# A change to a kernel

A Trainium2 kernel in raw Bass. Each change is traced through the code before it is run; then its result is given, and at the end why.

## The inputs

From the reference program:

~~~python
kernel_name = 'mk_adj_preln_d4_adj_r2_af1c97'
~~~

The reference program's inputs, by name, type and shape:

~~~text
x: float32 [1354, 256]
adj: float32 [1354, 1354]
L0_gnn_weight: float32 [256, 256]
L0_gnn_learnable_diag_1: float32 [256]
L0_gnn_bias: float32 [256]
L1_gnn_W_sa: float32 [256, 256]
L1_gnn_a_sa: float32 [1, 512]
L1_gnn_W_gcnb: float32 [256, 256]
L1_gnn_b_gcnb: float32 [256]
L1_gnn_Wa: float32 [1, 512]
L1_gnn_ba: float32 [1]
L1_gnn_Wb: float32 [1, 512]
L1_gnn_bb: float32 [1]
L2_gnn_W_stack: float32 [2, 256, 512]
L3_gnn_W1: float32 [256, 64]
L3_gnn_W2: float32 [64, 64]
L3_gnn_W3: float32 [256, 64]
L3_gnn_U1: float32 [2, 256, 256]
L3_gnn_U2: float32 [2, 256, 256]
L3_gnn_U3: float32 [2, 256, 256]
L3_gnn_gamma: float32 [256]
L3_gnn_beta: float32 [256]
~~~

## The kernel

This version passes the check below. Parts that the changes do not touch are left out, as marked.

~~~python
from contextlib import ExitStack
import concourse.bass as bass
from concourse import mybir
F32 = mybir.dt.float32
F32R = mybir.dt.float32r
U32 = mybir.dt.uint32
ALU = mybir.AluOpType
ACT = mybir.ActivationFunctionType
AX = mybir.AxisListType
P = 128
N = 1354
NT = -(-N // P)
NP = NT * P
D = 256
KB = D // P
BANK = 512
CHUNKS = [(c, min(BANK, N - c)) for c in range(0, N, BANK)]
LN_EPS = 1e-5
SLOPE = 0.01
P_NUC = 0.9
RT = 4
PIECES = [(0, 4), (4, 8), (8, NT)]
BASE_BITS = 0x38000000
TOP_BIT = 26
SEARCH_BITS = 27
COARSE_BITS = {"A0": 5, "A1": 8}
ACT_TILES = 4
T_BANKS = 5
T_FIRST = 2
# ... lines 30 to 36 stand in the diff
MSK = {name: NT * k for k, name in enumerate(["L1a", "L2a", "L2b"])}
KEEP = {name: NT * k for k, name in enumerate(["A0", "A1"])}
WPREP = {name: k + 1 for k, name in enumerate(["L0", "L1", "L1r", "L2a", "L2b", "L3q", "L3a"])}
NORM = {name: k + 1 for k, name in enumerate(["L0", "L1", "L2", "L3", "end"])}
def wait(eng, sem, value):
    if isinstance(value, int) and value <= 0:
        return
    eng.wait_ge(sem, value)
def pipeline(eng, *steps, peel=3, first=0, ring=2):
    def turn(t, place, static):
        for lag, step in steps:
            if static and not 0 <= t - lag < NT:
                continue
            step(t - lag, (place - lag) % ring)
    for t in range(first, peel):
        turn(t, t % ring, True)
    if peel < NT:
        assert (NT - peel) % ring == 0
        with eng.Fori(peel, NT - ring + 1, ring) as t:
            for k in range(ring):
                turn(t + k, (peel + k) % ring, False)
    for t in range(NT, NT + max(lag for lag, _ in steps)):
        turn(t, t % ring, True)
def later(step, first):
    def rest(t, place):
        if not isinstance(t, int) or t >= first:
            step(t, place)
# ... lines 64 to 67 left out
def build(nc, x, adjT, w0, d0, b0, w_sa, a_sa, w_gc, b_gc, wa, ba, wb, bb, w_l2, w1, w2, w3, u1, u2, u3, gamma,
          beta, out):
    with ExitStack() as ctx:
        def sb(name, shape, dt=F32, at=ctx):
            return at.enter_context(nc.sbuf_tensor(name, shape, dt))
        def sem(name):
            return ctx.enter_context(nc.semaphore(name))
        X = sb("x_rows", [P, NT, D])
        H = sb("h_rows", [P, NT, D])
        Y = sb("y_rows", [P, NT, D])
        with ExitStack() as whole:
            F1 = sb("feat1", [P, NT, D + 3], F32, whole)
# ... lines 80 to 82 left out
        FH = sb("feat_hi", [P, NT, D + 2], F32R)
        FL = sb("feat_lo", [P, NT, D + 2], F32R)
# ... lines 85 to 90 left out
        SH = sb("strip_hi_buf", [P, 2, NT, P], F32R)
        SL = sb("strip_lo_buf", [P, 2, NT, P], F32R)
# ... lines 93 to 109 left out
        nmax, zsum, rz, rowsum, rrow, colsum, rcol = (small[:, k, :] for k in range(7))
# ... lines 111 to 124 left out
        hT_H = SH[:, 0, 0:KB * RT, :].rearrange("p (k r) i -> p k r i", k=KB)
        hT_L = SL[:, 0, 0:KB * RT, :].rearrange("p (k r) i -> p k r i", k=KB)
        rows_in = TMP[:, 0:RT * D].rearrange("p (r d) -> p r d", r=RT)
        raw = TMP[:, 0:KB * 520].rearrange("p (k n) -> p k n", k=KB)
        strip = TMP[:, :].rearrange("p (j i) -> p j i", j=NT)
        expt = [Y[:, :, :].rearrange("p t d -> p (t d)")[:, b * NP:(b + 1) * NP] for b in range(2)]
        l1_strip = [*expt, L1S[:, 1, :]]
        with ExitStack() as scope:
            AT = sb("adj_t", [P, NT, NP], F32, scope)
# ... lines 134 to 167 left out
        SC = ctx.enter_context(nc.psum_tensor("scores", [P, 3 * BANK], F32))
        TP = ctx.enter_context(nc.psum_tensor("turned_ps", [P, 3 * BANK], F32))
        OUT = [ctx.enter_context(nc.psum_tensor(f"out{b}", [P, BANK], F32)) for b in range(2)]
        pbank = [[SC[:, 0:BANK], SC[:, BANK:2 * BANK], SC[:, 2 * BANK:]],
                 [OUT[0][:, :], OUT[1][:, :], TP[:, 2 * BANK:]]]
# ... lines 173 to 175 left out
        ld_adj, ld_small, ld_l1, ld_w, ld_late, stored = (sem(n) for n in (
            "ld_adj", "ld_small", "ld_l1", "ld_w", "ld_late", "stored"))
# ... lines 178 to 188 left out
        strip_hi, strip_lo = sem("strip_hi"), sem("strip_lo")
        gathered, gather_read = sem("gathered"), sem("gather_read")
# ... lines 191 to 205 left out
        col_sums = sem("col_sums")
        dve_done = sem("dve_done")
        fin, x_beta = sem("final_rows"), sem("x_plus_beta")
        dve_mid, dve_tail, dve_seq = (sem(n) for n in ("dve_mid", "dve_tail", "dve_seq"))
# ... lines 210 to 234 left out
        def cols(t):
            return bass.ds(t * P, P)
        @block.sync
        def _(sp):
# ... lines 239 to 244 left out
            for t in range(NT):
                sp.dma_start(AT[:, t, :], adjT[t * P:(t + 1) * P, :]).then_inc(ld_adj, 16)
# ... lines 247 to 250 left out
            sp.wait_ge(turned, PJ["L0"] + NT)
# ... lines 252 to 262 left out
            sp.wait_ge(strip_lo, STR["L2a"] + NT)
            sp.wait_ge(strip_hi, STR["L2a"] + NT)
            sp.dma_start(raw[:, :, 0:2 * D], w_rows(w_l2[1])).then_inc(ld_w, 16)
            sp.wait_ge(strip_lo, STR["L2b"] + NT)
            sp.wait_ge(strip_hi, STR["L2b"] + NT)
            sp.dma_start(raw[:, :, 128:192], w_rows(w3)).then_inc(ld_w, 16)
            sp.wait_ge(gather_read, GA["L2b"] + NT)
            sp.dma_start(gam[:, :], gamma.rearrange("(a n) -> a n", a=1).broadcast_to([P, D])).then_inc(ld_late, 16)
            sp.dma_start(bet[:, :], beta.rearrange("(a n) -> a n", a=1).broadcast_to([P, D])).then_inc(ld_late, 16)
            def adj_strips(read, tiles, place):
                for t in tiles:
                    for chain, tile in read(t):
                        sp.wait_ge(chain, tile)
                    sp.dma_start(ADJ[:, place(t) % 2, :, :],
                                 adjT[:, t * P:(t + 1) * P].rearrange("(j p) i -> p j i", p=P)
                                 ).then_inc(ld_strip[place(t) % 2], 16)
            def u_weights():
                for c, u in enumerate([u1[0], u2[0], u1[1], u2[1]]):
                    sp.dma_start(UW[:, :, c * D:(c + 1) * D], w_rows(u)).then_inc(ld_u, 16)
            sp.wait_ge(projected, PJ["L2b"] + NT)
# ... lines 283 to 286 left out
            sp.wait_ge(strip_turned, SCO["A0"] + NT)
# ... lines 288 to 292 left out
            for k, (t0, t1) in enumerate(PIECES):
# ... lines 294 to 301 left out
        for name, count in (("L0", 1), ("L1", 6), ("L1r", 2), ("L2a", 1), ("L2b", 1), ("L3q", 1), ("L3a", 2)):
# ... lines 303 to 305 left out
        def _(pool):
# ... lines 307 to 316 left out
            def stage_q(s0, kb, src_hi, src_lo, dst_hi, dst_lo):
                def step(t, b):
                    wait(pool, scored, s0 + t - 1)
                    pool.tensor_copy(dst_hi(b), src_hi[:, 0:kb, cols(t)])
                    pool.tensor_copy(dst_lo(b), src_lo[:, 0:kb, cols(t)]).then_inc(q_staged, 1)
# ... lines 322 to 326 left out
            for name in ("L2a", "L2b"):
                pool.wait_ge(proj_read, PJ[name] + NT)
                pool.wait_ge(proj_hi, PJ[name] + NT)
                pipeline(pool, (0, q_l2(SCO[name])))
            for name, pj in (("A0", "L3q"), ("A1", "L3a")):
                pool.wait_ge(proj_read, PJ[pj] + NT)
                pool.wait_ge(proj_hi, PJ[pj] + NT)
                pipeline(pool, (0, q_a(SCO[name])))
                if name == "A0":
# ... lines 336 to 338 left out
                    pool.tensor_tensor(X[:, :, :], X[:, :, :], bet[:, :].rearrange("p (a d) -> p a d", a=1).broadcast_to(
                        [P, NT, D]), ALU.add).then_inc(x_beta, 1)
        @block.scalar
        def _(act):
            def split_w(name, dst, src):
                act.wait_ge(raw_ready, WPREP[name])
                act.activation(dst, src, ACT.Copy).then_inc(w_hi, 1)
# ... lines 346 to 349 left out
            def stage_norm(p0):
                def step(t, r):
                    wait(act, turned, p0 + t - 3)
                    act.activation(rows_in[:, r:r + 1, :], X[:, bass.ds(t, 1), :], ACT.Relu,
                                   bias=nmr[:, bass.ds(t, 1)], scale=rstd[:, bass.ds(t, 1)]).then_inc(staged, 1)
                return step
            def stage_copy(p0, src):
                def step(t, r):
                    wait(act, turned, p0 + t - 3)
                    act.activation(rows_in[:, r:r + 1, :], src[:, bass.ds(t, 1), :], ACT.Copy).then_inc(staged, 1)
                return step
            def turn(p0):
                def step(t, r):
                    wait(act, turned, p0 + t + 1)
                    wait(act, projected, p0 + t - 2 - r % 2)
                    act.activation(hT_H[:, :, r, :], turned_bank(r % 2), ACT.Copy).then_inc(turn_hi, 1)
                return step
            def evac(p0, *parts):
                def step(t, r):
                    wait(act, projected, p0 + t + 1)
                    ins = None
                    for part in parts:
                        done = part(t, r)
                        ins = ins if done is None else done
                    ins.then_inc(proj_hi, 1)
                return step
            def project_rows(p0, stage, *parts, peel=7, before=()):
                pipeline(act, (2, turn(p0)), (0, stage), *before, (4, evac(p0, *parts)), peel=peel, ring=RT)
            def turned_part(dst, banks):
                def part(t, r):
                    for c, n, src, which in turned_products(t, r, banks):
                        ins = act.activation(dst(c, n)[:, which, :], src, ACT.Copy)
                    return ins if turned_products(t, r, banks) else None
                return part
            def copy_part(dst, bank, c0, n, scale=None):
                def part(t, r):
                    b = r % 2
                    if scale is None:
                        return act.activation(dst(t), pbank[b][bank][:, c0:c0 + n], ACT.Copy)
                    return act.activation(dst(t), pbank[b][bank][:, c0:c0 + n], ACT.Copy,
                                          scale=scale[:, bass.ds(t, 1)])
                return part
            def hi_of_tmp(name, src):
                def step(t, b):
                    wait(act, masked, MSK[name] + t + 1)
                    wait(act, gathered, GA[name] + t - 1)
                    act.activation(SH[:, b, :, :], jrows(src[b]), ACT.Copy).then_inc(strip_hi, 1)
                return step
            def exp_l2(s0):
                def step(t, b):
                    wait(act, maxed, s0 + t + 1)
                    wait(act, strip_turned, s0 + t - 1)
# ... lines 402 to 419 stand in the diff
                PJ["L1"], stage_norm(PJ["L1"]), copy_part(lambda t: F1[:, bass.ds(t, 1), 0:D + 2], 0, 0, D + 2),
                copy_part(lambda t: SLB[:, cols(t)], 2, 0, P))
            act.wait_ge(projected, PJ["L1"] + NT)
            act.wait_ge(proj_read, PJ["L1"] + NT)
            def z_l1(t):
                if t >= 3:
                    act.wait_ge(gathered, GAL1A[t - 3])
                z = jrows(l1_strip[t % 3])
                for j in range(NT):
                    ins = act.activation(z[:, j, :], SLB[:, cols(t)], ACT.Identity, bias=vab[:, j, 2:3])
                ins.then_inc(z_summed, 1)
            def exp_l1(t):
# ... lines 432 to 444 left out
            split_w("L2a", WH[:, :, 0:2 * D], raw[:, :, 0:2 * D])
            for t0, t1 in PIECES:
                act.wait_ge(gather_read, GAL1A[t1 - 1])
# ... lines 448 to 450 left out
            def norm_h(t, r=0):
                act.activation(H[:, bass.ds(t, 1), :], X[:, bass.ds(t, 1), :], ACT.Relu, bias=nmr[:, bass.ds(t, 1)],
                               scale=rstd[:, bass.ds(t, 1)]).then_inc(h_rows, 1)
            for name in ("L2a", "L2b"):
                if name == "L2b":
                    split_w("L2b", WH[:, :, 0:2 * D], raw[:, :, 0:2 * D])
                    act.wait_ge(gather_read, GA["L2a"] + NT)
                act.wait_ge(w_lo, WPREP[name])
                act.wait_ge(gathered, GA[name])
                project_rows(
                    PJ[name], stage_norm(PJ[name]) if name == "L2a" else stage_copy(PJ[name], H), copy_part(lambda t: FH[:, bass.ds(t, 1), 0:D], 0, 0, D),
                    turned_part(lambda c, n: TH[:, :, bass.ds(c, n)], 2),
                    before=[(1, norm_h)] if name == "L2a" else [])
                act.wait_ge(pads, 1)
                act.wait_ge(projected, PJ[name] + NT)
                pipeline(act, (0, exp_l2(SCO[name])), (1, hi_of_tmp(name, [TMP, TMP])))
            act.wait_ge(gathered, GA["L2b"] + NT)
            act.wait_ge(gather_read, GA["L2b"] + NT)
# ... lines 469 to 471 left out
            project_rows(
                PJ["L3q"], stage_norm(PJ["L3q"]), lambda t, r: act.activation(relu_sum[:, bass.ds(t, 1)], var[:, bass.ds(t, 1)], ACT.Copy),
                turned_part(lambda c, n: TQH[:, :, bass.ds(c, n)], 1), before=[(1, norm_h)])
            def exp_a(s0):
                def step(t, b):
                    wait(act, maxed, s0 + t + 1)
                    act.activation(E[:, bass.ds(t, 1), :], [SC, TP][b][:, 0:N], ACT.Exp, bias=nmax[:, bass.ds(t, 1)],
                                   accum_out=zsum[:, bass.ds(t, 1)]).then_inc(exped, 1)
                return step
            def coarse(name):
                out2 = UA[:, :, :].rearrange("p t d -> p (t d)")
                before = COARSE_BITS["A0"] if name == "A1" else 0
                with act.Fori(0, COARSE_BITS[name], 1) as i:
                    act.wait_ge(cand_ready, i + (before + 1))
                    for k in range(2 * ACT_TILES):
                        t = DVE_TILES + k // 2
                        if k >= 2:
                            act.wait_ge(act_step, i * (2 * ACT_TILES) + (before * 2 * ACT_TILES + k - 1))
                        act.activation(out2[:, (k % 2) * N:(k % 2 + 1) * N], E[:, t, :],
                                       [ACT.Relu, ACT.Sign][k % 2], bias=nudged[:, t:t + 1],
                                       accum_out=[relu_sum, sign_sum][k % 2][:, t:t + 1]).then_inc(act_step, 1)
            def strip_of_turned(name):
                def step(t, b):
                    wait(act, strip_turned, SCO[name] + t + 1)
                    wait(act, gathered, GA[name] + t - 1)
                    act.activation(ADJ[:, b, :, :], turned_a[b], ACT.Copy).then_inc(strip_hi, 1)
                return step
            def scale_s(t):
                act.wait_ge(s_gathered, min(t + 2 - t % 2, NT))
                act.activation(FG[:, t, 0:D], s_half(t), ACT.Copy, scale=rrow[:, t:t + 1])
                act.activation(FG[:, t, D:2 * D], s_half(t), ACT.Copy, scale=rcol[:, t:t + 1]).then_inc(s_scaled, 1)
            def scale_t(t):
# ... lines 504 to 506 left out
                act.activation(UR[:, t % 2, 0:D], t_bank(t)[:, 0:D], ACT.Copy, scale=rrow[:, t:t + 1])
                act.activation(UR[:, t % 2, D:2 * D], t_bank(t)[:, D:2 * D], ACT.Copy,
                               scale=rcol[:, t:t + 1]).then_inc(t_scaled, 1)
            def copy_t(t):
# ... lines 511 to 513 left out
                for b in range(2):
                    ins = act.activation(UT[:, t % 2, 2 * KB * b:2 * KB * (b + 1), :],
                                         OUT[b][:, :].rearrange("p (k i) -> p k i", k=2 * KB), ACT.Copy)
                ins.then_inc(t_copied, 1)
            def out_t(t):
                act.wait_ge(t_product, t + 1)
                act.activation(Y[:, t, :], t_z, ACT.Copy).then_inc(t_done, 1)
# ... lines 521 to 527 left out
            pipeline(act, (0, exp_a(SCO["A0"])))
            coarse("A0")
# ... lines 530 to 533 left out
            pipeline(act, (0, strip_of_turned("A0")))
            split_w("L3a", WH[:, :, 0:2 * D], raw[:, :, 0:2 * D])
            act.wait_ge(gather_read, GA["A0"] + NT)
            act.wait_ge(w_lo, WPREP["L3a"])
            project_rows(
                PJ["L3a"], stage_copy(PJ["L3a"], UA), copy_part(lambda t: H[:, bass.ds(t, 1), :], 0, D, D),
                turned_part(lambda c, n: TQH[:, :, bass.ds(c, n)], 1))
            pipeline(act, (0, exp_a(SCO["A1"])))
            coarse("A1")
            finish_t(T_FIRST, NT)
            act.wait_ge(projected, PJ["L3a"] + NT)
            pipeline(act, (0, strip_of_turned("A1")))
# ... lines 546 to 548 left out
            def last(t):
                act.activation(Y[:, bass.ds(t, 1), :], Y[:, bass.ds(t, 1), :], ACT.Identity,
                               bias=nmr[:, bass.ds(t, 1)], scale=rstd[:, bass.ds(t, 1)]).then_inc(fin_a, 1)
            each_tile(act, last)
        @block.tensor
        def _(pe):
            def turn(p0):
                def step(t, r):
                    b = r % 2
                    wait(pe, staged, p0 + t + 1)
                    wait(pe, turn_hi, p0 + t - 1)
                    wait(pe, turn_lo, p0 + t - 1)
                    for k in range(KB):
                        ins = pe.transpose(TP[:, BANK * b + k * P:BANK * b + (k + 1) * P],
                                           rows_in[:, r, k * P:(k + 1) * P], ident[:, :])
                    ins.then_inc(turned, 1)
                return step
            def rows_times(r, dst, wh, wl, c0, n):
                terms = [(hT_H, wh), (hT_L, wh), (hT_H, wl)]
                for m, (left, right) in enumerate(terms):
                    for k in range(KB):
                        ins = pe.matmul(dst, left[:, k, r, :], right[:, k, c0:c0 + n], start=(m == 0 and k == 0),
                                        stop=(m == 2 and k == KB - 1))
                return ins
            def rows_times_turned(r0, r1, dst, wh, wl, c0):
                terms = [(wh, hT_H), (wh, hT_L), (wl, hT_H)]
                for m, (left, right) in enumerate(terms):
                    for k in range(KB):
                        ins = pe.matmul(dst, left[:, k, c0:c0 + P], right[:, k, r0:r1, :], start=(m == 0 and k == 0),
                                        stop=(m == 2 and k == KB - 1))
                return ins
            def turned_blocks(t, r, wh, wl, blocks):
                ins = None
                for k in range(blocks):
                    _, n = turned_width(t, r)
                    if n:
                        bank = pbank[r // 2][1 + k // 2]
                        ins = rows_times_turned(r + 1 - n // P, r + 1, bank[:, (k % 2) * n:(k % 2 + 1) * n], wh, wl, k * P)
                return ins
            def project(p0, body):
                def step(t, r):
                    wait(pe, turn_lo, p0 + t + 1)
                    wait(pe, turn_hi, p0 + t + 1)
                    body(t, r).then_inc(projected, 1)
                return step
            def rows_read(p0, t):
                wait(pe, proj_read, p0 + t - 1)
                wait(pe, proj_hi, p0 + t - 1)
            def blocks_read(p0, t, r):
                back = 3 if r % 2 else 2
                wait(pe, proj_read, p0 + t - back)
# ... lines 600 to 614 stand in the diff
            def gather_adj(bank, features, t, n):
                for j in range(NT):
# ... lines 617 to 625 stand in the diff
                gather_adj(OUT[0], F1, t, D + 3)
            def gather_l1a(t):
                pe.wait_ge(masked, t + 1)
                if t >= 1:
                    pe.wait_ge(gather_read, GAL1A[t - 1])
                for j in range(NT):
                    ins = pe.matmul(OUT[1][:, 0:D + 1], jrows(l1_strip[t % 3])[:, j, :], F2[:, j, 0:D + 1],
                                    start=(j == 0), stop=(j == NT - 1))
                ins.then_inc(gathered, 1)
            def gather_whole(name):
                def step(t, b):
                    wait(pe, strip_hi, STR[name] + t + 1)
                    wait(pe, gather_read, GA[name] + t - 1)
                    for j in range(NT):
                        ins = pe.matmul(OUT[b][:, 0:D], ADJ[:, b, j, :], H[:, j, :], start=(j == 0), stop=(j == NT - 1))
                    ins.then_inc(gathered, 1)
                return step
            def scores_l2(s0):
                def step(t, b):
                    wait(pe, q_staged, s0 + t + 1)
                    wait(pe, exped, s0 + t)
                    for c, n in CHUNKS:
                        for m, (q, k2) in enumerate([(QH, TH), (QL, TH), (QH, TL)]):
                            for k in range(KB):
                                ins = pe.matmul(SC[:, c:c + n], q[:, b, k, :], k2[:, KB + k, c:c + n],
                                                start=(m == 0 and k == 0), stop=(m == 2 and k == KB - 1))
                    ins.then_inc(scored, 1)
                return step
            def turn_l2(s0, m0):
                def step(t, b):
                    wait(pe, exped, s0 + t + 1)
                    wait(pe, masked, m0 + t)
                    for j in range(NT):
                        ins = pe.transpose(TP[:, j * P:(j + 1) * P], expt[b][:, j * P:(j + 1) * P], ident[:, :])
                    ins.then_inc(strip_turned, 1)
                return step
            def scores_a(s0):
                def step(t, b):
                    wait(pe, q_staged, s0 + t + 1)
                    wait(pe, exped, s0 + t - 1)
                    for c, n in CHUNKS:
                        for m, (q, k2) in enumerate([(AQH, TQH), (AQL, TQH), (AQH, TQL)]):
                            ins = pe.matmul([SC, TP][b][:, c:c + n], q[:, b, :], k2[:, 1, c:c + n], start=(m == 0),
                                            stop=(m == 2))
                    ins.then_inc(scored, 1)
                return step
            def turn_a(name):
                def step(t, b):
                    wait(pe, kept, KEEP[name] + t + 1)
                    wait(pe, strip_hi, STR[name] + t - 1)
                    for j in range(NT):
                        ins = pe.transpose(turned_a[b][:, j, :], kept_t[b][:, j * P:(j + 1) * P], ident[:, :])
                    ins.then_inc(strip_turned, 1)
                return step
            one = (0, FH, FL, D)
            pe.wait_ge(consts, 7)
            pe.wait_ge(w_lo, WPREP["L0"])
            def proj_l0(t, r):
                rows_read(PJ["L0"], t)
                return rows_times(r, pbank[r % 2][0], WH, WL, 0, 2 * D)
            project_rows(PJ["L0"], proj_l0)
# ... lines 687 to 693 stand in the diff
                rows_read(PJ["L1"], t)
                bank = pbank[r % 2]
                rows_times(r, bank[0][:, 0:D + 6], WH, WL, 0, D + 6)
                rows_times(r, bank[1][:, 0:D], WH, WL, D + 6, D)
                return rows_times_turned(r, r + 1, bank[2][:, 0:P], WrH, WrL, 0)
            project_rows(PJ["L1"], proj_l1)
            pe.wait_ge(proj_read, PJ["L1"] + NT)
            pe.wait_ge(proj_hi, PJ["L1"] + NT)
            pe.wait_ge(raw_ready, WPREP["L1r"])
            pe.wait_ge(ld_w, LD["L1r"])
            for k in range(KB):
                ins = pe.transpose(TP[0:64, k * P:(k + 1) * P], raw[:, k, 0:64], ident[:, :])
# ... lines 706 to 714 left out
            def proj_l2(p0):
                def body(t, r):
# ... lines 717 to 719 left out
                    return rows_times(r, pbank[r % 2][0][:, 0:D], WH, WL, 0, D)
                return body
            for name in ("L2a", "L2b"):
                pe.wait_ge(w_lo, WPREP[name])
                pe.wait_ge(w12_d, 1)
                pe.wait_ge(gather_read, GA[name])
                pe.wait_ge(masked, MSK[name])
                if name != "L2a":
                    pe.wait_ge(exped, SCO[name])
                project_rows(PJ[name], proj_l2(PJ[name]))
                pe.wait_ge(proj_read, PJ[name] + NT)
                pe.wait_ge(proj_hi, PJ[name] + NT)
                pipeline(pe, (0, scores_l2(SCO[name])), (1, turn_l2(SCO[name], MSK[name])), (2, gather(name, one)))
# ... lines 733 to 744 left out
            def turn_t(t):
# ... lines 746 to 748 left out
                for b, rows in enumerate([FG[:, t, :], UR[:, t % 2, :]]):
                    for k in range(2 * KB):
                        ins = pe.transpose(OUT[b][:, k * P:(k + 1) * P], rows[:, k * P:(k + 1) * P], ident[:, :])
# ... lines 752 to 761 left out
            def raised(name, k):
                pe.wait_ge(flag_ready, 2 * (name == "A1") + k + 1)
                pe.matmul(flag_out[:, k:k + 1], onezero[:, 0, 0:1], flags[:, k:k + 1], start=True,
                          stop=True).then_inc(flag_sum, 1)
                pe.wait_ge(flag_read, 2 * (name == "A1") + k + 1)
            def proj_l3a(t, r):
# ... lines 768 to 770 left out
                return rows_times(r, pbank[r % 2][0], WH, WL, 0, 2 * D)
            def proj_l3q(t, r):
                blocks_read(PJ["L3q"], t, r)
                both = turned_blocks(t, r, VQH, VQL, 2)
                return both if both is not None else pe.transpose(pbank[0][0][:, 0:P], ident[:, :], ident[:, :])
            project_rows(PJ["L3q"], proj_l3q)
            for name, pj in (("A0", "L3q"), ("A1", "L3a")):
                pe.wait_ge(proj_read, PJ[pj] + NT)
                pe.wait_ge(proj_hi, PJ[pj] + NT)
                pipeline(pe, (0, scores_a(SCO[name])))
                pe.wait_ge(exped, SCO[name] + NT)
                if name == "A0":
# ... lines 783 to 813 left out
                pipeline(pe, (0, turn_a(name)), (1, gather_whole(name)))
                if name == "A0":
                    pe.wait_ge(w_lo, WPREP["L3a"])
                    pe.wait_ge(gather_read, GA["A0"] + NT)
                    project_rows(PJ["L3a"], proj_l3a)
        @block.vector
        def _(dve):
# ... lines 821 to 833 left out
            def stat(t, src):
                return dve.bn_stats(stats[:, bass.ds(t, 1), :], src[:, bass.ds(t, 1), :])
            def norm_stats(name):
# ... lines 837 to 839 left out
                dve.tensor_scalar(var[:, :], mv[:, :, 1], LN_EPS, None, ALU.add).then_inc(var_ready, 1)
# ... lines 841 to 847 left out
            def turn(p0):
                def step(t, r):
                    wait(dve, turn_hi, p0 + t + 1)
                    wait(dve, projected, p0 + t - 2 - r % 2)
                    dve.tensor_tensor(hT_L[:, :, r, :], turned_bank(r % 2), hT_H[:, :, r, :].bitcast(F32),
                                      ALU.subtract).then_inc(turn_lo, 1)
                return step
# ... lines 855 to 860 left out
            def evac(p0, body):
                def step(t, r):
                    wait(dve, projected, p0 + t + 1)
                    wait(dve, proj_hi, p0 + t + 1)
                    body(t, r).then_inc(proj_read, 1)
                return step
            def project_rows(p0, body, peel=7):
                pipeline(dve, (2, turn(p0)), (4, evac(p0, body)), peel=peel, ring=RT)
            def lo_of_turned(t, r, dst_lo, dst_hi, banks):
                ins = None
                for c, n, src, which in turned_products(t, r, banks):
                    ins = lo(dst_lo[:, which, bass.ds(c, n)], src, dst_hi[:, which, bass.ds(c, n)])
                return ins
            def lo(dst, src, hi):
                return dve.tensor_tensor(dst, src, hi.bitcast(F32), ALU.subtract)
            def read(g0, body):
                def step(t, b):
                    wait(dve, gathered, g0 + t + 1)
                    body(t, b).then_inc(gather_read, 1)
                return step
            one = lambda a, t: a[:, bass.ds(t, 1)]
            row = lambda a, t, n=D: a[:, bass.ds(t, 1), 0:n]
            for k, (t0, t1) in enumerate(PIECES):
                dve.wait_ge(ld_x[k], 16)
                for t in range(t0, t1):
                    ins = stat(t, X)
            then(ins)
            dve.wait_ge(ld_small, 16 * 2)
            then(dve.tensor_scalar(d1[:, :], d1[:, :], 1.0, None, ALU.add))
            dve.wait_ge(ld_w, LD["L0"])
            for k in range(KB):
                ins = dve.tensor_scalar(raw[:, k, D:2 * D], raw[:, k, 0:D], d1[:, k:k + 1], None, ALU.mult)
            ins.then_inc(raw_ready, 1)
            split_w("L0", WL[:, :, 0:2 * D], raw[:, :, 0:2 * D], WH[:, :, 0:2 * D])
            norm_stats("L0")
# ... lines 896 to 904 stand in the diff
            for k in range(KB):
                for side in range(2):
                    then(dve.tensor_tensor_reduce(out=junk[:, :], in0=raw[:, k, D + 6:D + 6 + D],
                                                  in1=abc[:, side * D:(side + 1) * D], scale=1.0, scalar=0.0,
                                                  op0=ALU.mult, op1=ALU.add, accum_out=wlr[:, k, side:side + 1]))
            dve.tensor_copy(raw[:, :, D + 4:D + 5], wlr[:, :, 1:2])
            dve.memset(raw[:, :, D + 5:D + 6], 0.0).then_inc(raw_ready, 2)
            split_w("L1", WL[:, :, 0:D + 6 + D], raw[:, :, 0:D + 6 + D], WH[:, :, 0:D + 6 + D])
            split_w("L1r", WrL[:, :, :], wlr[:, :, 0:1].broadcast_to([P, KB, P]), WrH[:, :, :])
            link_x0 = chain(dve_mid, 1)
# ... lines 915 to 924 stand in the diff
            then(dve.tensor_scalar(colsum, colsum, 1.0, 1e-12, ALU.add, ALU.max))
            then(dve.reciprocal(rcol, colsum))
            def evac_l1(t, r):
                b = r % 2
                dve.tensor_copy(row(F2, t), pbank[b][1][:, 0:D])
                return dve.tensor_copy(vab[:, bass.ds(t, 1), :], pbank[b][0][:, D + 2:D + 5])
            project_rows(PJ["L1"], evac_l1)
            dve.wait_ge(w12_t, 1)
            dve.tensor_copy(raw[0:64, 1, 128:128 + D], TP[0:64, 0:D]).then_inc(w12_c, 1)
            dve.wait_ge(w12_m, 1)
            dve.tensor_copy(W12[:, :, :], TP[:, BANK:BANK + 128].rearrange("p (k n) -> p k n", k=KB)).then_inc(w12_d, 1)
            dve.wait_ge(proj_read, PJ["L1"] + NT)
            dve.wait_ge(proj_hi, PJ["L1"] + NT)
            for c in range(2):
                ins = dve.tensor_scalar(vab[:, :, c:c + 1], vab[:, :, c:c + 1], bab[:, c:c + 1], None, ALU.add)
# ... lines 940 to 945 left out
            def mask_l1(t):
                dve.wait_ge(e_raw, t + 1)
                e = jrows(l1_strip[t % 3])
                dve.scalar_tensor_tensor(out=e, in0=AT[:, :, cols(t)], scalar=0.0, in1=e, op0=ALU.not_equal,
                                         op1=ALU.mult).then_inc(masked, 1)
            def read_l1b(t):
                dve.wait_ge(gathered, GAL1B[t])
                dve.tensor_tensor(tab[:, t, :], OUT[0][:, D:D + 2], vab[:, t, 0:2], ALU.add).then_inc(gate_in, 1)
                dve.tensor_copy(rowsum[:, t:t + 1], OUT[0][:, D + 2:D + 3])
                dve.tensor_tensor(U1B[:, t, :], OUT[0][:, 0:D], bgc[:, :], ALU.add).then_inc(gather_read, 1)
            link_t = chain(dve_tail, 5)
            def read_l1a(t):
                dve.wait_ge(gate_out, t + 1)
                dve.tensor_scalar(tab[:, t, :], tab[:, t, :], 1.0, None, ALU.add).then_inc(dve_tail, 1)
                dve.wait_ge(gathered, GAL1A[t])
                link_t(t, 2, dve.tensor_scalar(den[:, t:t + 1], OUT[1][:, D:D + 1], 1e-5, None, ALU.add))
# ... lines 962 to 965 left out
                dve.scalar_tensor_tensor(out=U1B[:, t, :], in0=OUT[1][:, 0:D], scalar=ra[:, t:t + 1],
                                         in1=U1B[:, t, :], op0=ALU.mult, op1=ALU.add).then_inc(gather_read, 1)
            def add_piece(k):
                t0, t1 = PIECES[k]
                dve.wait_ge(sig_out, k + 1)
                then(dve.tensor_tensor(X[:, t0:t1, :], X[:, t0:t1, :], U1B[:, t0:t1, :], ALU.add))
                for t in range(t0, t1):
                    stat(t, X)
# ... lines 974 to 981 left out
            dve.wait_ge(ld_w, LD["L2a"])
            mark(raw_ready)
            split_w("L2a", WL[:, :, 0:2 * D], raw[:, :, 0:2 * D], WH[:, :, 0:2 * D])
# ... lines 985 to 990 left out
            then(dve.tensor_scalar(rowsum, rowsum, 1.0, 1e-12, ALU.add, ALU.max))
            then(dve.reciprocal(rrow, rowsum))
            norm_stats("L2")
            for b in range(2):
                ins = dve.memset(expt[b][:, N:NP], 0.0)
            ins.then_inc(pads, 1)
            mark(x_l1)
            for name in ("L2a", "L2b"):
                last = name == "L2b"
                if last:
                    dve.wait_ge(gather_read, GA["L2a"] + NT)
                    dve.wait_ge(ld_w, LD["L2b"])
                    mark(raw_ready)
                    split_w("L2b", WL[:, :, 0:2 * D], raw[:, :, 0:2 * D], WH[:, :, 0:2 * D])
                def evac_l2(t, r):
                    ins = lo(row(FL, t), pbank[r % 2][0][:, 0:D], row(FH, t))
                    both = lo_of_turned(t, r, TL, TH, 2)
                    return ins if both is None else both
                project_rows(PJ[name], evac_l2)
                def top(t, b):
                    wait(dve, scored, SCO[name] + t + 1)
                    dve.tensor_reduce(one(nmax, t), SC[:, 0:N], AX.X, ALU.max, negate=True).then_inc(maxed, 1)
                def mask(t, b):
                    wait(dve, strip_turned, SCO[name] + t + 1)
                    wait(dve, strip_hi, STR[name] + t)
                    wait(dve, strip_lo, STR[name] + t)
                    dve.tensor_tensor(strip, TPS, AT[:, :, cols(t)], ALU.mult).then_inc(masked, 1)
                def lo_masked(t, b):
                    wait(dve, strip_hi, STR[name] + t + 1)
                    wait(dve, gathered, GA[name] + t - 1)
                    lo(SL[:, b, :, :], strip, SH[:, b, :, :]).then_inc(strip_lo, 1)
                link2 = chain(dve_tail, 4 if last else 2)
                def read_l2(t, b):
                    wait(dve, exped, SCO[name] + t + 1)
                    link2(t, 1, dve.reciprocal(one(rz, t), one(zsum, t)))
                    link2(t, 2, dve.scalar_tensor_tensor(out=vrow[:, :], in0=OUT[b][:, 0:D], scalar=one(rz, t),
                                                         in1=row(H, t), op0=ALU.mult, op1=ALU.add))
                    ins = dve.scalar_tensor_tensor(out=row(H, t), in0=vrow[:, :], scalar=SLOPE, in1=vrow[:, :],
                                                   op0=ALU.mult, op1=ALU.max)
                    if last:
                        link2(t, 3, ins)
                        link2(t, 4, dve.tensor_tensor(row(X, t), row(X, t), row(H, t), ALU.add))
                        ins = stat(t, X)
                    return ins
                pipeline(dve, (0, top), (1, mask), (1, lo_masked), (2, read(GA[name], read_l2)))
            dve.wait_ge(gather_read, GA["L2b"] + NT)
# ... lines 1037 to 1042 left out
            def evac_l3q(t, r):
                both = lo_of_turned(t, r, TQL, TQH, 1)
                return dve.memset(one(mass, t), 0.0) if both is None else both
            project_rows(PJ["L3q"], evac_l3q)
            dve.wait_ge(consts, 7)
            for name in ("A0", "A1"):
                def top_a(t, b):
                    wait(dve, scored, SCO[name] + t + 1)
                    dve.tensor_reduce(one(nmax, t), [SC, TP][b][:, 0:N], AX.X, ALU.max, negate=True).then_inc(maxed, 1)
                pipeline(dve, (0, top_a))
                dve.wait_ge(exped, SCO[name] + NT)
                n = int(name == "A1")
# ... lines 1055 to 1058 left out
                def search(s, turns, base, own):
# ... lines 1060 to 1063 left out
                    def search_turn(i):
# ... lines 1065 to 1085 left out
                        if own < NT:
                            dve.wait_ge(act_step, i * (2 * ACT_TILES) + ((n * COARSE_BITS["A0"] + 1) * 2 * ACT_TILES))
# ... lines 1088 to 1115 left out
                def look_below(s, base):
                    def below_upper(t):
                        if t >= 2:
                            dve.wait_ge(s, base + 2 * t - 1)
                        dve.scalar_tensor_tensor(out=kept_t[t % 2][:, 0:N], in0=E[:, t, :], scalar=upper[:, t:t + 1],
                                                 in1=E[:, t, :], op0=ALU.is_lt, op1=ALU.mult,
                                                 accum_out=below[:, t:t + 1]).then_inc(s, 1)
# ... lines 1123 to 1137 left out
                    dve.tensor_reduce(over, m8, AX.X, ALU.add).then_inc(s, 1)
# ... lines 1139 to 1143 left out
                    dve.tensor_reduce(acc, m8, AX.X, ALU.add).then_inc(s, 1)
# ... lines 1145 to 1149 left out
                def mass_above(s, base, dst):
# ... lines 1151 to 1154 left out
                    dve.tensor_reduce(dst, m8, AX.X, ALU.add).then_inc(s, 1)
                    dve.wait_ge(s, base + 3)
                    dve.tensor_tensor(dst, dst, in9[:, :, 0], ALU.add).then_inc(s, 1)
# ... lines 1158 to 1172 left out
                def settle_ties():
# ... lines 1174 to 1186 left out
                    for t in range(NT):
                        dve.tensor_scalar(EQ[:, t, :], E[:, t, :], upper[:, t:t + 1], 0.0, ALU.is_equal, ALU.add,
                                          accum_out=ties[:, t:t + 1]).then_inc(m, 1)
                    dve.wait_ge(m, m4 + NT)
                    m5 = m4 + NT
                    for k, (dst, left, right, op) in enumerate([
                            (acc, upper, ties, ALU.mult), (acc, acc, strict, ALU.add), (acc, acc, target, ALU.is_lt),
                            (bad, strict, target, ALU.is_ge), (bad, bad, acc, ALU.max), (bad, bad, tied, ALU.mult)], 1):
                        dve.tensor_tensor(dst, left, right, op).then_inc(m, 1)
                        dve.wait_ge(m, m5 + k)
                    m6 = [m5 + 6]
                    def step(ins):
                        m6[0] += 1
                        ins.then_inc(m, 1)
                        dve.wait_ge(m, m6[0])
                    any_bad = raised_flag(1, bad, step)
                    with dve.If(any_bad >= 1):
                        g = general[name]
                        b1 = search(g, SEARCH_BITS, 0, NT)
                        for t in range(NT):
                            if t >= 2:
                                dve.wait_ge(g, b1 + t - 1)
                            dve.scalar_tensor_tensor(out=kept_t[t % 2][:, 0:N], in0=E[:, t, :], scalar=cut[:, t:t + 1],
                                                     in1=E[:, t, :], op0=ALU.is_gt, op1=ALU.mult,
                                                     accum_out=strict[:, t:t + 1]).then_inc(g, 1)
# ... lines 1212 to 1220 left out
                    dve.tensor_scalar(tied, tied, -2.0 * N, 2.0 * N + 1.0, ALU.mult, ALU.add).then_inc(s, 1)
# ... lines 1222 to 1224 left out
                    dve.tensor_tensor(qlim, qlim, tied, ALU.add).then_inc(s, 1)
                    dve.wait_ge(s, 5)
                def drop_ties(t):
# ... lines 1228 to 1234 left out
                    dve.scalar_tensor_tensor(out=E[:, t, :], in0=tie_row[1], scalar=-2.0, in1=E[:, t, :],
                                             op0=ALU.mult, op1=ALU.add).then_inc(s, 1)
                    dve.wait_ge(s, 5 + 3 * t + 3)
                def keep_e(t, b):
                    wait(dve, strip_turned, SCO[name] + t - 1)
                    dve.scalar_tensor_tensor(out=kept_t[b][:, 0:N], in0=E[:, bass.ds(t, 1), :], scalar=one(upper, t),
                                             in1=E[:, bass.ds(t, 1), :], op0=ALU.is_ge, op1=ALU.mult,
                                             accum_out=one(zkept, t)).then_inc(kept, 1)
# ... lines 1243 to 1255 left out
                with dve.If(unsettled < 1):
                    mark(flag_ready)
                    mark(flag_read)
                    dve.wait_ge(t_done, T_FIRST if name == "A0" else NT)
                    pipeline(dve, (0, keep_e), (2, read(GA[name], read_a)), peel=NT)
                with dve.If(unsettled >= 1):
                    settle_ties()
                    dve.wait_ge(t_done, T_FIRST if name == "A0" else NT)
                    pipeline(dve, (0, keep_untied), (2, read(GA[name], read_a)), peel=NT)
                dve.wait_ge(gather_read, GA[name] + NT)
# ... lines 1266 to 1278 left out
            for t0, t1 in PIECES:
# ... lines 1280 to 1283 left out
                dve.tensor_tensor(Y[:, t0:t1, :], Y[:, t0:t1, :], X[:, t0:t1, :], ALU.add).then_inc(fin, 1)
# ... lines 1285 to 1308 left out
~~~

## The check

Each version is built for the chip and then run in the instruction-level simulator with its race detector on. The run must end, and the outputs must be finite and agree with the reference within bounds. A version can fail by a data race, a semaphore race, a deadlock, NaN or inf, wrong values, a read of memory that it has not written, or a refusal by the build. The simulator fills memory that was never written with NaN and refuses most reads of bytes that still belong to an earlier tile.

## Change 1, to the kernel above

~~~diff
--- before.py
+++ after.py
@@ -30,7 +30,7 @@
 DVE_TILES = NT - ACT_TILES
 PJ = {name: NT * k for k, name in enumerate(["L0", "L1", "L2a", "L2b", "L3q", "L3a"])}
 GA = {name: NT * k for k, name in enumerate(["L0", "L1b", "L1a", "L2a", "L2b", "A0", "A1"])}
-STR = {name: NT * k for k, name in enumerate(["L2a", "L2b", "A0", "A1"])}
+STR = {name: NT * k for k, name in enumerate(["L0", "L2a", "L2b", "A0", "A1"])}
 GAL1A = [GA["L1b"] + 2 * t + 2 for t in range(NT)]
 GAL1B = [GA["L1b"] + 2 * t + 1 for t in range(NT)]
 SCO = {name: NT * k for k, name in enumerate(["L2a", "L2b", "A0", "A1"])}
@@ -402,18 +402,34 @@
                     act.activation(expt[b][:, 0:N], SC[:, 0:N], ACT.Exp, bias=nmax[:, bass.ds(t, 1)],
                                    accum_out=zsum[:, bass.ds(t, 1)]).then_inc(exped, 1)
                 return step
+            def strip_l0(t, b):
+                wait(act, gathered, GA["L0"] + t - 1)
+                act.activation(SH[:, 1 - b, :, :], AT[:, :, cols(t)], ACT.Copy).then_inc(strip_hi, 1)
+                if not isinstance(t, int) or t >= 1:
+                    act.wait_ge(col_sums, t)
+                act.activation(expt[0], AT[:, bass.ds(t, 1), :], ACT.Copy,
+                               accum_out=colsum[:, bass.ds(t, 1)]).then_inc(col_sums, 1)
+            def first_strip_l0(t, r):
+                if isinstance(t, int) and t == NT - 1:
+                    act.wait_ge(ld_adj, 16 * NT)
+                    strip_l0(0, 0)
             split_w("L0", WH[:, :, 0:2 * D], raw[:, :, 0:2 * D])
             for loaded in ld_x:
                 act.wait_ge(loaded, 16)
             root("L0")
             act.wait_ge(w_lo, WPREP["L0"])
-            project_rows(PJ["L0"], stage_norm(PJ["L0"]), copy_part(lambda t: F1[:, bass.ds(t, 1), 0:D], 0, D, D))
+            project_rows(PJ["L0"], stage_norm(PJ["L0"]), copy_part(lambda t: FH[:, bass.ds(t, 1), 0:D], 0, D, D),
+                         before=[(3, first_strip_l0)])
             act.wait_ge(projected, PJ["L0"] + NT)
+            strip_l0(1, 1)
+            strip_l0(2, 0)
             split_w("L1", WH[:, :, 0:D + 6 + D], raw[:, :, 0:D + 6 + D])
             act.activation(WrH[:, :, :], wlr[:, :, 0:1].broadcast_to([P, KB, P]), ACT.Copy).then_inc(w_hi, 1)
+            for t in range(3, NT):
+                strip_l0(t, t % 2)
+            act.wait_ge(gathered, GA["L0"] + NT)
             act.activation(F2[:, :, D:D + 1], onezero[:, :, 0:1], ACT.Copy)
             act.activation(F1[:, :, D + 2:D + 3], onezero[:, :, 0:1], ACT.Copy)
-            act.wait_ge(gathered, GA["L0"] + NT)
             root("L1")
             act.wait_ge(w_lo, WPREP["L1r"])
             project_rows(
@@ -600,15 +616,16 @@
                 wait(pe, proj_hi, p0 + t - back)
             def project_rows(p0, body, peel=7):
                 pipeline(pe, (1, turn(p0)), (3, project(p0, body)), peel=peel, ring=RT)
-            def gather(name, *groups):
-                def step(t, b):
+            def gather(name, *groups, swap=False):
+                def step(t, place):
+                    b = 1 - place if swap else place
                     wait(pe, strip_hi, STR[name] + t + 1)
                     wait(pe, strip_lo, STR[name] + t + 1)
                     wait(pe, gather_read, GA[name] + t - 1)
                     for c0, fh, fl, n in groups:
                         for m, (left, right) in enumerate([(SH, fh), (SL, fh), (SH, fl)]):
                             for j in range(NT):
-                                ins = pe.matmul(OUT[b][:, c0:c0 + n], left[:, b, j, :], right[:, j, 0:n],
+                                ins = pe.matmul(OUT[place][:, c0:c0 + n], left[:, b, j, :], right[:, j, 0:n],
                                                 start=(m == 0 and j == 0), stop=(m == 2 and j == NT - 1))
                     ins.then_inc(gathered, 1)
                 return step
@@ -617,9 +634,6 @@
                     ins = pe.matmul(bank[:, 0:n], AT[:, j, cols(t)], features[:, j, 0:n], start=(j == 0),
                                     stop=(j == NT - 1))
                 ins.then_inc(gathered, 1)
-            def gather_l0(t, b):
-                wait(pe, gather_read, GA["L0"] + t - 1)
-                gather_adj(OUT[b], F1, t, D)
             def gather_l1b(t):
                 if t >= 1:
                     pe.wait_ge(gather_read, GAL1B[t - 1])
@@ -687,7 +701,7 @@
             pe.wait_ge(proj_read, PJ["L0"] + NT)
             pe.wait_ge(proj_hi, PJ["L0"] + NT)
             pe.wait_ge(ld_adj, 16 * NT)
-            pipeline(pe, (0, gather_l0), peel=NT)
+            pipeline(pe, (0, gather("L0", one, swap=True)))
             pe.wait_ge(w_lo, WPREP["L1r"])
             pe.wait_ge(gather_read, GA["L0"] + NT)
             def proj_l1(t, r):
@@ -896,9 +910,20 @@
             link0 = chain(dve_tail, 1)
             def evac_l0(t, r):
                 b = r % 2
+                lo(row(FL, t), pbank[b][0][:, D:2 * D], row(FH, t))
                 link0(t, 1, dve.tensor_tensor(row(X, t), row(X, t), pbank[b][0][:, 0:D], ALU.add))
                 return dve.tensor_tensor(row(X, t), row(X, t), bcast[:, :], ALU.add)
-            project_rows(PJ["L0"], evac_l0)
+            def strip_rest_l0(t, b):
+                wait(dve, strip_hi, STR["L0"] + t + 1)
+                wait(dve, gathered, GA["L0"] + t - 1)
+                lo(SL[:, 1 - b, :, :], AT[:, :, cols(t)], SH[:, 1 - b, :, :]).then_inc(strip_lo, 1)
+            def first_rest_l0(t, r):
+                if isinstance(t, int) and t == NT - 1:
+                    dve.wait_ge(ld_adj, 16 * NT)
+                    strip_rest_l0(0, 0)
+            pipeline(dve, (2, turn(PJ["L0"])), (3, first_rest_l0), (4, evac(PJ["L0"], evac_l0)), peel=7, ring=RT)
+            strip_rest_l0(1, 1)
+            strip_rest_l0(2, 0)
             dve.wait_ge(proj_read, PJ["L0"] + NT)
             dve.wait_ge(ld_w, LD["L1"])
             dve.wait_ge(ld_l1, 16 * 4)
@@ -915,10 +940,11 @@
             def read_l0(t, b):
                 link_x0(t, 1, dve.tensor_tensor(row(X, t), row(X, t), OUT[b][:, 0:D], ALU.subtract))
                 return stat(t, X)
-            def sum_column(t, b):
-                dve.tensor_reduce(one(colsum, t), AT[:, bass.ds(t, 1), :], AX.X, ALU.add).then_inc(col_sums, 1)
-            dve.wait_ge(ld_adj, 16 * NT)
-            pipeline(dve, (0, sum_column), (0, read(GA["L0"], read_l0)))
+            read_tile_l0 = read(GA["L0"], read_l0)
+            for t in range(NT):
+                if t + 3 < NT:
+                    strip_rest_l0(t + 3, (t + 3) % 2)
+                read_tile_l0(t, t % 2)
             dve.wait_ge(gather_read, GA["L0"] + NT)
             norm_stats("L1")
             dve.wait_ge(col_sums, NT)
~~~

### Trace

1. The hunks in order.
 - `STR` gains "L0" in front, so L2a, L2b, A0, A1 move from 0, 11, 22, 33 to 11, 22, 33, 44 (NT = 11) on `strip_hi` and `strip_lo`.
 - ACT gains `strip_l0` (AT to SH, plus a row sum of AT into `colsum`, with `expt[0]` as dump) and `first_strip_l0`. L0 features go to FH instead of F1, and the wait on `gathered` 11 moves above the F2 and F1 column writes.
 - PE `gather` gains `swap` and writes `OUT[place]`.
 - `gather_l0` is removed, and the L0 call becomes `gather("L0", one, swap=True)` with the default peel.
 - DVE evacuates FL, adds `strip_rest_l0` into SL, drops `sum_column` and unrolls the reads.

2. Do the renumbered counts agree? ACT adds 11 to `strip_hi` in L0 (t = 0, 1, 2, then 3..10), and DVE adds 11 to `strip_lo` (0, 1, 2, then 3..10 inside the read loop). The printed later waits, on SP, PE and DVE, go through `STR[...]`. For example, L2a `lo_masked` at t=0 waits for 12, the first L2a increment. The shift is consistent.

3. Are the first strips emitted exactly once? `pipeline` with peel 7 and ring 4 calls lag 3 with integers 0..3 in the peel. In the Fori (7 to 8, step 4) the turns are 7..10, so `t-3` is 4..7, never NT-1, and nothing is emitted. In the tail turns 11..14, turn 13 gives t-3 = 10 = NT-1, and the strip is emitted there, on ACT and DVE alike. (11-7) % 4 = 0 satisfies the assertion. Once each.

4. Does strip 0 damage hT? `hT_H = SH[:, 0, 0:8, :]` and `hT_L` lie in slot 0. Strip 0 has b=0 and uses slot `1 - b` = 1, while projections still read slot 0. The two do not meet. AT is complete, since both engines wait for `ld_adj` 16*NT = 176.

5. Strip 1 writes slot 0. ACT has passed `act.wait_ge(projected, PJ["L0"] + NT)`, so all PE reads of hT are finished; those projections had waited for `turn_lo`, so the DVE reads of hT_H are finished too. DVE writes SL slot 0 after `strip_hi` 2, which ACT posts after that wait. Ordered.

6. Slot reuse, by hand. Strip 2 goes to slot 1 after `gathered` >= 1, gather 0 having read slot 1 (place 0, swap gives b = 1). Strip 3 goes to slot 0 after `gathered` >= 2. Strip 10 goes to slot 1 after `gathered` >= 9, meaning gather 8 is complete. DVE uses the same counts for SL and adds `strip_hi` >= t+1. PE waits for both strip counts, so DVE's read of SH also precedes ACT's reuse.

7. Could PE's Fori choose the wrong slot? Peel 3, ring 2: (11-3) % 2 = 0. The first dynamic trip has t=3 with place 3 % 2 = 1, so b = 0. ACT put strip 3 in `1 - 1` = 0. The output `OUT[1]` is what `read_tile_l0(3, 1)` reads. The last, t=10, has place 0, slot 1, OUT[0]. All match.

8. Can the engines lock?
 - ACT emits strip 0 during the projection tail without needing PE or DVE. DVE's rest 0 needs `strip_hi` 1, and ACT's remaining evacuations need only PE.
 - PE gather 0 needs `proj_read` and `proj_hi` 11, then gives `gathered` 1, which frees strip 2. DVE rest 2 needs `strip_hi` 3, posted before ACT's `split_w("L1")` waits for `raw_ready`. DVE then prepares raw, and ACT splits.
 - Read loop t=0: rest 3 needs `strip_hi` 4, so `gathered` 2. Gather 1 needs no read count (1-1 = 0). Read 0 follows and frees gather 2 (`gather_read` >= 1).
 - t=1: rest 4 needs `gathered` 3, given by gather 2. Middle t=5: rest 8 needs `gathered` 7, that is gather 6, which needs `gather_read` 5, posted by read 4. Last, t=8..10: no rest is emitted; gather 10 needs `gather_read` 9, from read 8. No cycle.

9. Do FH and FL collide with F1? F1 is allocated in `whole`, whose scope ends before FH and FL are allocated, so they may share bytes. L0 no longer writes F1. The F2 and F1 column writes now follow `act.wait_ge(gathered, GA["L0"] + NT)`, after the last PE read of FH and FL. DVE's F2 writes in `evac_l1` wait for `projected` beyond L0, later on PE's queue than the gathers. The moved wait closes this.

10. FL's first read: `lo(row(FL, t), ...)` runs after DVE's wait for `proj_hi` t+1, so FH row t exists and the two PSUM readers of the bank are serialized. PE waits for `proj_read` 11 before gathering. The increment sits on the third op; `link0` waits for the second op before it, and the lo subtraction is earlier on DVE's strict FIFO. PE reuses the bank only after that count. n = D = 256, so columns D and D+1 of FH, unwritten in L0, are never read.

11. `colsum` and the dump. The dump `expt[0]` is NP = 1408 wide, as is AT's row; [P, NP] against [P, 1, NP] mixes ranks in the way `exp_a` already does with E and SC. ACT's successive dumps are ordered by `act.wait_ge(col_sums, t)`, t=1 after one increment and so on. The Trainium skill's ScalarE page gives ACTIVATE an accumulator output that adds fp32 results along the free dimension, so the sum is the old one. DVE uses `colsum` after `col_sums` 11.

12. Could `z_l1(0)` write `expt[0]` while dump 10 is open? ACT waits for `proj_read` PJ["L1"]+NT first, and DVE posts that only after its `col_sums` NT wait. Closed. Whether anything else lives in Y, or in slot 1 of SH and SL, during L0 depends on omitted lines; the printed ones show no such user.

13. Operands and values. AT, SH, SL and `expt` are SBUF tensors, legal for ACT and DVE; matmul pairs F32R with F32R in three terms, as L2 does. Groups in OUT start with `start` on m=0, j=0 only, one open group per bank. OUT[0] and OUT[1] also serve as `pbank[1]`, released by the two NT waits before the gather. Hi times hi, lo times hi, and hi times lo keep near-fp32 accuracy.

14. Weighing: the riskiest new access is the FH/FL overlay against the F1/F2 writes, closed by the moved `gathered` wait; the next is hT against strip 1, closed by the `projected` wait. What remains is an unseen alias of Y or slot 1. The forecast is a pass.

Verdict before the run: it passes the check (chance of passing: 83 in 100).

### Result

The version passed the check. It also gave the right result on a Trainium2 chip.

## Why change 1 passed

A near version failed with a data race:

~~~text
PsumBankConflict: PSUM bank conflict (core 0): PE WRITE(out0) and the earlier DVE READ(out0) both use PSUM bank 6, partitions 0-31, and nothing orders them: the earlier instruction is DVE instruction #113 and engine PE is only synchronized with DVE instructions through #112.
Prior Instruction I-5773 : DVE TensorTensor wait:S[gathered]>=9 out=[dt.float32@x_rows_set+2048:[[2816, 128], [1, 256]]] in=[dt.float32@x_rows_set+2048:[[2816, 128], [1, 256]], dt.float32@out0_set:[[512, 128], [1, 256]]] op=AluOpType.subtract  update:S[dve_mid]++1
[cut]
~~~

From that version to this one:

~~~diff
--- before.py
+++ after.py
@@ -626,5 +626,5 @@
                         for m, (left, right) in enumerate([(SH, fh), (SL, fh), (SH, fl)]):
                             for j in range(NT):
-                                ins = pe.matmul(OUT[b][:, c0:c0 + n], left[:, b, j, :], right[:, j, 0:n],
+                                ins = pe.matmul(OUT[place][:, c0:c0 + n], left[:, b, j, :], right[:, j, 0:n],
                                                 start=(m == 0 and j == 0), stop=(m == 2 and j == NT - 1))
                     ins.then_inc(gathered, 1)
~~~

The place most easily broken is the split in `gather` between strip slot and PSUM bank. `swap=True` makes `b = 1 - place` for SH and SL, but the output stays on `OUT[place]`. Before gather t, PE waits for `gather_read` t-1, which covers reads 0 to t-2. Read t-2 is the last earlier user of `OUT[t % 2]`, and `read_tile_l0(t, t % 2)` reads that same bank, so the count suffices.

The near version wrote `OUT[b]`, the bank that read t-1 uses. The message names `out0` and a DVE read with `wait:S[gathered]>=9`, which is t=8. With the swap, gather 9 (place 1, b 0) also writes OUT[0], and its wait of 8 covers only reads 0 to 7. That agrees with PE being synchronized only through #112 when the read is #113.

For t up to 7, `strip_rest_l0(t + 3, ...)` waits for `gathered` t+2 before read t, so gather t+1 has already finished. From t=8 no such wait is issued, which likely explains why the report falls there. The rule, that PE and DVE must be ordered on a PSUM bank, comes from the message and from the Trainium skill's page on PSUM.

The trace in hindsight. The forecast was right. Step 7 decided the bank pairing: gather 3 has place 1, slot 0 and OUT[1], as `read_tile_l0(3, 1)` reads. It did not test bank reuse; step 8 used the `gather_read` counts for progress only, and step 14 did not rank this bank among the risks. Recounted, the counts of steps 2, 3, 6 and 8 hold: 12 as the first L2a increment, turn 13 for strip 0, `gathered` 9 for strip 10, `gather_read` 9 for gather 10. Step 12 rested partly on left-out lines for aliases of Y and slot 1, and step 11 leaned on `exp_a` for mixed ranks; the pass settles both for the checker, and the chip run gave the right result.

To carry over. When a change swaps the slot index of a double-buffered input, check that the PSUM output index still matches its reader and that the wait count covers the last read of that bank.
